# A change to a kernel

A Trainium2 kernel in Tile for eight cores. Each change is traced through the code before it is run; then its result is given, and at the end why.

## The inputs

From the reference program:

~~~python
kernel_name = 'mk_seq_preln_d1_jaxref_r4_6215c9'
~~~

The reference program's inputs, by name, type and shape, before any split over the cores:

~~~text
L0_attn_x: bfloat16 [8, 1024, 256]
L0_attn_in_proj_w: bfloat16 [1024, 256]
L0_attn_conv_w: bfloat16 [512, 512, 4]
L0_attn_conv_b: bfloat16 [512]
L0_attn_dt_w: bfloat16 [512, 512]
L0_attn_dt_b: bfloat16 [512]
L0_attn_A_log: bfloat16 [512, 16]
L0_attn_D: bfloat16 [512]
L0_attn_B_w: bfloat16 [16, 512]
L0_attn_C_w: bfloat16 [16, 512]
L0_attn_out_w: bfloat16 [256, 512]
L0_ffn_gate_w: bfloat16 [8, 256]
L0_ffn_w_gate: bfloat16 [8, 256, 352]
L0_ffn_w_up: bfloat16 [8, 256, 352]
L0_ffn_w_down: bfloat16 [8, 352, 256]
L0_ffn_sw_gate: bfloat16 [256, 352]
L0_ffn_sw_up: bfloat16 [256, 352]
L0_ffn_sw_down: bfloat16 [352, 256]
L0_ffn_shared_gate_w: bfloat16 [1, 256]
~~~

## The kernel

This version passes the check below.

~~~python
from contextlib import ExitStack, nullcontext
from concourse import mybir
from concourse.masks import make_identity
OP = mybir.AluOpType
ACT = mybir.ActivationFunctionType
BF = mybir.dt.bfloat16
F32 = mybir.dt.float32
C8 = ("core_a", "core_b", "hbm")
GROUPS = [list(range(8))]
T, DM, DI, NS = 1024, 256, 512, 16
SIZES = (384, 384, 256)
STARTS = (0, 384, 768)
NCH = len(SIZES)
LM = max(SIZES)
E, I = 8, 352
ITS = [(0, 128), (128, 128), (256, 96)]
EPS_A, EPS_B = 1.078125, 9.275972843170166e-07
EXPM5 = 0.006737946999085467
def input_shard_spec():
    return {"L0_attn_x": (C8, None, None)}
def kernel(tc, ins, outs):
    nc = tc.nc
    V, S, G, PE, SP = nc.vector, nc.scalar, nc.gpsimd, nc.tensor, nc.sync
    g = {k.split("_", 1)[1]: v for k, v in ins.items()}
    x_d = g["attn_x"]
    with ExitStack() as st:
        const = st.enter_context(tc.sbuf_pool(name="const", bufs=1))
        chk = st.enter_context(tc.sbuf_pool(name="chk", bufs=2))
        ring = st.enter_context(tc.sbuf_pool(name="ring", bufs=4))
        wk = st.enter_context(tc.sbuf_pool(name="wk", bufs=2))
        sm = st.enter_context(tc.sbuf_pool(name="sm", bufs=2))
        ident = const.tile([128, 128], BF, name="ident")
        make_identity(nc, ident[:])
        load_cm = tc.sbuf_pool(name="load", bufs=1)
        load = load_cm.__enter__()
        ps0_cm = tc.psum_pool(name="ps0", bufs=8)
        ps0 = ps0_cm.__enter__()
        def pst(shape, dt=F32):
            return ps0.tile(list(shape), dt, name="ps0_t", tag="ps0_t")
        cw = []
        for a in range(4):
            t = load.tile([128, DI * 4], BF, name=f"cw{a}")
            cw.append(t)
        xs = const.tile([128, 8, DM], BF, name="xs")
        def ld_cw(a):
            SP.dma_start(out=cw[a][:], in_=g["attn_conv_w"][a * 128:(a + 1) * 128, :, :].rearrange("o i k -> o (i k)"))
        ld_cw(0)
        SP.dma_start(out=xs[:], in_=x_d[0, :, :].rearrange("(a p) c -> p a c", p=128))
        for a in range(1, 4):
            ld_cw(a)
        ipx = load.tile([128, 4, DM], BF, name="ipx")
        SP.dma_start(out=ipx[:], in_=g["attn_in_proj_w"][0:DI, :].rearrange("(a p) c -> p a c", p=128))
        bcw = load.tile([32, DI], BF, name="bcw")
        SP.dma_start(out=bcw[0:16, :], in_=g["attn_B_w"][:, :])
        SP.dma_start(out=bcw[16:32, :], in_=g["attn_C_w"][:, :])
        dtw = load.tile([128, 4, DI], BF, name="dtw")
        SP.dma_start(out=dtw[:], in_=g["attn_dt_w"][:, :].rearrange("(a p) i -> p a i", p=128))
        alog = load.tile([128, 4, NS], BF, name="alog")
        S.dma_start(out=alog[:], in_=g["attn_A_log"][:, :].rearrange("(a p) n -> p a n", p=128))
        small = load.tile([128, 3, 4], BF, name="small")
        with nc.allow_non_contiguous_dma("per-channel vectors"):
            for k, nm in enumerate(("attn_conv_b", "attn_dt_b", "attn_D")):
                S.dma_start(out=small[:, k, :], in_=g[nm][:].rearrange("(a p) -> p a", p=128))
        ipz = load.tile([128, 4, DM], BF, name="ipz")
        SP.dma_start(out=ipz[:], in_=g["attn_in_proj_w"][DI:2 * DI, :].rearrange("(a p) c -> p a c", p=128))
        ow = load.tile([128, 2, DI], BF, name="ow")
        SP.dma_start(out=ow[:], in_=g["attn_out_w"][:, :].rearrange("(a p) i -> p a i", p=128))
        gw = load.tile([9, DM], BF, name="gw")
        SP.dma_start(out=gw[0:8, :], in_=g["ffn_gate_w"][:, :])
        SP.dma_start(out=gw[8:9, :], in_=g["ffn_shared_gate_w"][:, :])
        mhalf = const.tile([128, 8], F32, name="mhalf")
        V.memset(mhalf[:], -0.5)
        zer = const.tile([1, 512], BF, name="zer")
        V.memset(zer[:], 0.0)
        NBM = LM // 64
        duT = [const.tile([65, NBM, 4, 128], BF, name=f"duT{i}") for i in range(2)]
        Bd = [const.tile([65, NBM, NS, 64], BF, name=f"Bd{i}") for i in range(2)]
        eps = const.tile([1, 2, 512], BF, name="eps")
        V.memset(eps[:, 0, :], EPS_A)
        V.memset(eps[:, 1, :], EPS_B)
        for i in range(2):
            S.dma_start(out=duT[i][64:65, :, :, :].rearrange("p a b c -> p (a b c)").rearrange("p (x y) -> p x y", y=512),
                        in_=eps[:, 0, :].unsqueeze(1).to_broadcast([1, NBM, 512]))
            S.dma_start(out=Bd[i][64:65, :, :, :].rearrange("p a b c -> p (a b c)").rearrange("p (x y) -> p x y", y=512),
                        in_=eps[:, 1, :].unsqueeze(1).to_broadcast([1, 2 * NBM, 512]))
        xnT = const.tile([128, 2, 3 + T], BF, name="xnT")
        V.memset(xnT[:, :, 0:3], 0.0)
        hl = const.tile([128, 4, NS], BF, name="hl")
        zs = const.tile([128, 4, T], BF, name="zs")
        last_act = [None]
        def act(*args, **kw):
            with tc.issue_after(last_act[0]) if last_act[0] is not None else nullcontext():
                i = S.activation(*args, **kw)
            last_act[0] = i.ins if hasattr(i, "ins") else i
        def ln_stats(mv, src):
            stt = sm.tile([128, 6], F32, name="stt")
            V.bn_stats(stt[:], src)
            V.bn_aggr(mv, stt[:])
        def ln_rstd(mv, n):
            rs = sm.tile([128, n], F32, name="rs", padded_shape=[128, 4])
            ve = sm.tile([128, n], F32, name="ve", padded_shape=[128, 4])
            V.tensor_scalar(ve[:], mv[:, 0:n, 1], 1e-5, None, OP.add)
            G.tensor_tensor(rs[:], ve[:], mhalf[:, 0:n], OP.pow)
            return rs
        def ln1(lo, hi, pst):
            mv = sm.tile([128, 4, 2], F32, name="mv")
            for tt in range(lo, hi):
                ln_stats(mv[:, tt - lo, :], xs[:, tt, :])
            rs = ln_rstd(mv, hi - lo)
            for tt in range(lo, hi):
                xn = wk.tile([128, DM], BF, name="xn")
                V.tensor_scalar(xn[:], xs[:, tt, :], mv[:, tt - lo, 0:1], rs[:, tt - lo:tt - lo + 1], OP.subtract, OP.mult)
                pt = pst((128, 2, 128), BF)
                for cc_ in range(2):
                    PE.transpose(pt[:, cc_, :], xn[:, cc_ * 128:(cc_ + 1) * 128], ident[:])
                a = tt * 128 + 3
                S.copy(xnT[:, :, a:a + 128], pt[:])
        cwT = load.tile([128, 4, 4, DI], BF, name="cwT")
        wcv = const.tile([128, 8, DI], BF, name="wcv")
        ln1(0, 3, pst)
        for k in range(4):
            for ib in range(4):
                p0 = pst((128, DI), BF)
                for a in range(4):
                    PE.transpose(p0[:, a * 128:(a + 1) * 128],
                                 cw[a][:].rearrange("o (i k) -> o i k", k=4)[:, ib * 128:(ib + 1) * 128, k], ident[:])
                if (k * 4 + ib) % 2:
                    V.tensor_copy(cwT[:, k, ib, :], p0[:])
                else:
                    S.copy(cwT[:, k, ib, :], p0[:])
        for k in range(4):
            for c in range(2):
                p1 = pst((128, DI))
                for ib in range(4):
                    PE.matmul(p1[:], lhsT=ipx[:, ib, c * 128:(c + 1) * 128], rhs=cwT[:, k, ib, :], start=(ib == 0), stop=(ib == 3))
                if c:
                    V.tensor_copy(wcv[:, c * 4 + k, :], p1[:])
                else:
                    S.copy(wcv[:, c * 4 + k, :], p1[:])
        bcT = const.tile([128, 4, 32], BF, name="bcT")
        p5 = pst((128, 4, 32), BF)
        for ib in range(4):
            PE.transpose(p5[:, ib, :], bcw[:, ib * 128:(ib + 1) * 128], ident[0:32, 0:32])
        V.tensor_copy(bcT[:], p5[:])
        dtT = const.tile([128, 4, DI], BF, name="dtT")
        for ib in range(4):
            p2 = pst((128, DI), BF)
            for a in range(4):
                PE.transpose(p2[:, a * 128:(a + 1) * 128], dtw[:, a, ib * 128:(ib + 1) * 128], ident[:])
            V.tensor_copy(dtT[:, ib, :], p2[:])
        smf = const.tile([128, 3, 4], F32, name="smf")
        V.tensor_copy(smf[:], small[:])
        hdtb = const.tile([128, 4], F32, name="hdtb")
        V.tensor_scalar(hdtb[:], smf[:, 1, :], 0.5, None, OP.mult)
        An = const.tile([128, 4, NS], F32, name="An")
        act(An[:], alog[:], ACT.Exp)
        V.tensor_scalar(An[:], An[:], -1.0, None, OP.mult)
        dD = const.tile([128, 4, 128], BF, name="dD")
        for a in range(4):
            V.tensor_scalar(dD[:, a, :], ident[:], smf[:, 2, a:a + 1], None, OP.mult)
        zT = const.tile([128, 2, DI], BF, name="zT")
        owT = const.tile([128, 4, DM], BF, name="owT")
        gT = const.tile([128, 2, 9], BF, name="gT")
        def late_consts():
            for c in range(2):
                p4 = ps((128, 4, 128), BF)
                for a in range(4):
                    PE.transpose(p4[:, a, :], ipz[:, a, c * 128:(c + 1) * 128], ident[:])
                S.copy(zT[:, c, :], p4[:].rearrange("p a b -> p (a b)"))
            for ib in range(4):
                p4 = ps((128, 2, 128), BF)
                for a in range(2):
                    PE.transpose(p4[:, a, :], ow[:, a, ib * 128:(ib + 1) * 128], ident[:])
                S.copy(owT[:, ib, :], p4[:].rearrange("p a b -> p (a b)"))
            p6 = ps((128, 2, 16), BF)
            for c in range(2):
                PE.transpose(p6[:, c, 0:9], gw[:, c * 128:(c + 1) * 128], ident[0:9, 0:9])
            S.copy(gT[:], p6[:, :, 0:9])
        ps0_cm.__exit__(None, None, None)
        psw = st.enter_context(tc.psum_pool(name="psw", bufs=3, reuse_waits="tile"))
        psb = st.enter_context(tc.psum_pool(name="psb", bufs=2, reuse_waits="tile"))
        psy = st.enter_context(tc.psum_pool(name="psy", bufs=1, reuse_waits="tile"))
        pso = st.enter_context(tc.psum_pool(name="pso", bufs=1, reuse_waits="tile"))
        c_d = nc.dram_tensor("c_scr", [NCH, 16, LM], BF)
        w_d = nc.dram_tensor("w_scr", [NCH, 9, LM], BF)
        def ps(shape, dt=F32):
            return psw.tile(list(shape), dt, name="psw_t", tag="psw_t")
        chunks = [dict() for _ in range(NCH)]
        def phase_a(c):
            d = chunks[c]
            t0, L = STARTS[c], SIZES[c]
            NB = L // 64
            u = chk.tile([128, 4, L], BF, name="u", padded_shape=[128, 4, LM])
            for o in range(4):
                pu = ps((128, L))
                n = 0
                for k in range(4):
                    for cc_ in range(2):
                        PE.matmul(pu[:], lhsT=wcv[:, cc_ * 4 + k, o * 128:(o + 1) * 128], rhs=xnT[:, cc_, t0 + k:t0 + k + L],
                                  start=(n == 0), stop=(n == 7))
                        n += 1
                S.activation(u[:, o, :], pu[:], ACT.Identity, bias=smf[:, 0, o:o + 1])
                yield
            pb = ps((16, L))
            for k in range(4):
                PE.matmul(pb[:], lhsT=bcT[:, k, 16:32], rhs=u[:, k, :], start=(k == 0), stop=(k == 3))
            bcs = wk.tile([16, L], BF, name="bcs", padded_shape=[16, LM])
            S.copy(bcs[:], pb[:])
            SP.dma_start(out=c_d[c, :, 0:L], in_=bcs[:])
            Cb = []
            for q in range(4):
                b = chk.tile([128, 4, L], BF, name=f"cb{q}", padded_shape=[128, 4, LM])
                SP.dma_start(out=b[:], in_=c_d[c, q * 4:q * 4 + 4, 0:L].unsqueeze(0).to_broadcast([128, 4, L]))
                Cb.append(b)
            pbt = ps((64, NB, NS))
            for tb in range(NB):
                for k in range(4):
                    PE.matmul(pbt[:, tb, :], lhsT=u[:, k, tb * 64:(tb + 1) * 64], rhs=bcT[:, k, 0:16], start=(k == 0), stop=(k == 3))
            btk = wk.tile([64, NB, NS], BF, name="btk", padded_shape=[64, NBM, NS])
            V.tensor_copy(btk[:], pbt[:])
            bd = Bd[c % 2]
            yield
            dt = chk.tile([128, 4, L], F32, name="dt", padded_shape=[128, 4, LM])
            dT = duT[c % 2]
            yg = chk.tile([128, 4, L], BF, name="yg", bufs=1, padded_shape=[128, 4, LM])
            d.update(u=u, Cb=Cb, dt=dt, bd=bd, dT=dT, yg=yg)
            def mk_bd(q, eng):
                eng.tensor_tensor(bd[0:64, 0:NB, q * 4:q * 4 + 4, :],
                                  btk[:, :, q * 4:q * 4 + 4].unsqueeze(3).to_broadcast([64, NB, 4, 64]),
                                  ident[0:64, 0:64].unsqueeze(1).unsqueeze(1).to_broadcast([64, NB, 4, 64]), OP.mult)
            for o in range(4):
                pd = ps((128, L))
                for k in range(4):
                    PE.matmul(pd[:], lhsT=dtT[:, k, o * 128:(o + 1) * 128], rhs=u[:, k, :], start=(k == 0), stop=(k == 3))
                th = wk.tile([128, L], F32, name="th", padded_shape=[128, LM])
                S.activation(th[:], pd[:], ACT.Tanh, bias=hdtb[:, o:o + 1], scale=0.5)
                V.tensor_scalar(th[:], th[:], 0.5, 0.5, OP.mult, OP.add)
                V.tensor_scalar(dt[:, o, :], th[:], 1e-4, 1.0, OP.max, OP.min)
                du = wk.tile([128, L], BF, name="du", padded_shape=[128, LM])
                V.tensor_tensor(du[:], dt[:, o, :], u[:, o, :], OP.mult)
                pd = ps((64, NB, 128), BF)
                for tb in range(NB):
                    PE.transpose(pd[:, tb, :], du[:, tb * 64:(tb + 1) * 64], ident[:])
                S.copy(dT[0:64, 0:NB, o, :], pd[:])
                mk_bd(o, V if c == 0 and o < 2 else G)
                yield
        def zgate(lo, hi):
            for o in range(4):
                pz = ps((128, hi - lo))
                for cc_ in range(2):
                    PE.matmul(pz[:], lhsT=zT[:, cc_, o * 128:(o + 1) * 128], rhs=xnT[:, cc_, 3 + lo:3 + hi],
                              start=(cc_ == 0), stop=(cc_ == 1))
                act(zs[:, o, lo:hi], pz[:], ACT.Silu)
        a_t, py_t = {}, {}
        def exps(k):
            c, m = divmod(k, 8)
            if c >= NCH:
                return
            o, q = divmod(m, 2)
            L = SIZES[c]
            a = ring.tile([128, 8, L], BF, name="a", bufs=3, padded_shape=[128, 8, LM])
            for j in range(8):
                act(a[:, j, :], chunks[c]["dt"][:, o, :], ACT.Exp, scale=An[:, o, q * 8 + j:q * 8 + j + 1])
            V.tensor_scalar(a[:], a[:], EXPM5, None, OP.max)
            a_t[k] = a
        def scan_group(c, o, q):
            d = chunks[c]
            L = SIZES[c]
            NB = L // 64
            if q == 0:
                py_t[0] = psy.tile([128, L], F32, name="py", padded_shape=[128, 512])
                PE.matmul(py_t[0][:], lhsT=dD[:, o, :], rhs=d["u"][:, o, :], start=True, stop=False)
            py = py_t[0]
            h = ring.tile([128, 4, L], BF, name="h", bufs=4, padded_shape=[128, 4, LM])
            a = a_t[c * 8 + o * 2 + q // 2]
            for j in range(4):
                n = q * 4 + j
                pb = psb.tile([128, L], F32, name="pb", padded_shape=[128, 512])
                for tb in range(NB):
                    PE.matmul(pb[:, tb * 64:(tb + 1) * 64], lhsT=d["dT"][:, tb, o, :], rhs=d["bd"][:, tb, n, :],
                              start=True, stop=True)
                V.tensor_tensor_scan(h[:, j, :], a[:, n % 8, :], pb[:],
                                     0.0 if c == 0 else hl[:, o, n:n + 1], op0=OP.mult, op1=OP.add)
            if c < NCH - 1:
                V.tensor_copy(hl[:, o, q * 4:q * 4 + 4], h[:, :, L - 1])
            G.tensor_tensor(h[:], h[:], d["Cb"][q][:], OP.mult)
            for j in range(4):
                PE.matmul(py[:], lhsT=ident[:], rhs=h[:, j, :], start=False, stop=(q == 3 and j == 3))
            if q == 3:
                V.tensor_tensor(d["yg"][:, o, :], py[:], zs[:, o, STARTS[c]:STARTS[c] + L], OP.mult)
        def scan(c, extra, nx):
            done = 0
            for k in range(16):
                if k % 2 == 0:
                    exps(c * 8 + k // 2 + 2)
                scan_group(c, k // 4, k % 4)
                want = (k + 1) * nx // 16 if c else (k + 1) * nx // 11
                while done < want:
                    next(extra, None)
                    done += 1
            for _ in extra:
                pass
        def moe(c):
            d = chunks[c]
            L = SIZES[c]
            TT, T0 = L // 128, STARTS[c] // 128
            last = c == NCH - 1
            x1 = bc.tile([128, TT, DM], F32, name="x1", padded_shape=[128, LM // 128, DM])
            x2T = bc.tile([128, 2, L], BF, name="x2T", padded_shape=[128, 2, LM])
            wT = bc.tile([9, L], BF, name="wT", padded_shape=[9, LM])
            mv = sm.tile([128, 4, 2], F32, name="mv")
            for tt in range(TT):
                po = ps((128, DM))
                for k in range(4):
                    PE.matmul(po[:], lhsT=d["yg"][:, k, tt * 128:(tt + 1) * 128], rhs=owT[:, k, :],
                              start=(k == 0), stop=(k == 3))
                V.tensor_tensor(x1[:, tt, :], po[:], xs[:, T0 + tt, :], OP.add)
                ln_stats(mv[:, tt, :], x1[:, tt, :])
                yield
            rs = ln_rstd(mv, TT)
            for tt in range(TT):
                x2 = wk.tile([128, DM], BF, name="x2")
                V.tensor_scalar(x2[:], x1[:, tt, :], mv[:, tt, 0:1], rs[:, tt:tt + 1], OP.subtract, OP.mult)
                pt = ps((128, 2, 128), BF)
                for cc_ in range(2):
                    PE.transpose(pt[:, cc_, :], x2[:, cc_ * 128:(cc_ + 1) * 128], ident[:])
                S.copy(x2T[:, :, tt * 128:(tt + 1) * 128], pt[:])
                yield
            pl = ps((128, TT, 9))
            for tt in range(TT):
                for cc_ in range(2):
                    PE.matmul(pl[:, tt, :], lhsT=x2T[:, cc_, tt * 128:(tt + 1) * 128], rhs=gT[:, cc_, :],
                              start=(cc_ == 0), stop=(cc_ == 1))
            lg = sm.tile([128, TT, 9], F32, name="lg", padded_shape=[128, 4, 9])
            V.tensor_copy(lg[:], pl[:])
            m8 = sm.tile([128, TT, 8], F32, name="m8", padded_shape=[128, 4, 8])
            for tt in range(TT):
                V.max(m8[:, tt, :], lg[:, tt, 0:8])
            lm = sm.tile([128, TT, 8], F32, name="lm", padded_shape=[128, 4, 8])
            V.tensor_tensor(lm[:], lg[:, :, 0:8], m8[:, :, 0:1].to_broadcast([128, TT, 8]), OP.subtract)
            act(lm[:], lm[:], ACT.Exp)
            we = sm.tile([128, TT, 8], F32, name="we", padded_shape=[128, 4, 8])
            V.tensor_tensor(we[:], lg[:, :, 0:8], m8[:, :, 1:2].to_broadcast([128, TT, 8]), OP.is_ge)
            V.tensor_tensor(we[:], we[:], lm[:], OP.mult)
            su = sm.tile([128, TT], F32, name="su", padded_shape=[128, 4])
            V.tensor_reduce(su[:], we[:], mybir.AxisListType.X, OP.add)
            V.reciprocal(su[:], su[:])
            w9 = sm.tile([128, TT, 9], BF, name="w9", padded_shape=[128, 4, 9])
            V.tensor_tensor(w9[:, :, 0:8], we[:], su[:].unsqueeze(2).to_broadcast([128, TT, 8]), OP.mult)
            sg = sm.tile([128, TT], F32, name="sg", padded_shape=[128, 4])
            S.activation(sg[:], lg[:, :, 8], ACT.Tanh, scale=0.5)
            V.tensor_scalar(w9[:, :, 8], sg[:], 0.5, 0.5, OP.mult, OP.add)
            pw = ps((9, TT, 128), BF)
            for tt in range(TT):
                PE.transpose(pw[:, tt, :], w9[:, tt, :], ident[:])
            S.copy(wT[:], pw[:].rearrange("p a b -> p (a b)"))
            SP.dma_start(out=w_d[c, :, 0:L], in_=wT[:])
            wb = bc.tile([128, 9, L], BF, name="wb", padded_shape=[128, 9, LM])
            SP.dma_start(out=wb[:], in_=w_d[c, :, 0:L].unsqueeze(0).to_broadcast([128, 9, L]))
            pos = pso.tile([128, 4, DM], F32, name="pos")
            for i in range((TT + 1) // 2):
                PE.matmul(pos[:, 2 * i:2 * i + 2, :], lhsT=zer[:, 0:128], rhs=zer[:].rearrange("p (a b) -> p a b", a=2),
                          start=True, stop=False, skip_group_check=True)
            yield
            for e0 in range(0, 9, 3):
                sl, wts = {}, {}
                for e in range(e0, e0 + 3):
                    wg = bc.tile([128, 2, I], BF, name="wg", bufs=3)
                    wu = bc.tile([128, 2, I], BF, name="wu", bufs=4)
                    wd = bc.tile([128, 3, DM], BF, name="wd", bufs=4)
                    sg_, su_, sd_ = ((g["ffn_w_gate"][e, :, :], g["ffn_w_up"][e, :, :], g["ffn_w_down"][e, :, :]) if e < 8 else
                                     (g["ffn_sw_gate"][:, :], g["ffn_sw_up"][:, :], g["ffn_sw_down"][:, :]))
                    SP.dma_start(out=wg[:], in_=sg_.rearrange("(c p) i -> p c i", p=128))
                    SP.dma_start(out=wu[:], in_=su_.rearrange("(c p) i -> p c i", p=128))
                    SP.dma_start(out=wd[:, 0:2, :], in_=sd_[0:256, :].rearrange("(k p) h -> p k h", p=128))
                    SP.dma_start(out=wd[0:96, 2, :], in_=sd_[256:352, :])
                    wts[e] = (wu, wd)
                    for it, (o, sz) in enumerate(ITS):
                        pg = ps((128, L))
                        for cc_ in range(2):
                            PE.matmul(pg[0:sz, :], lhsT=wg[:, cc_, o:o + sz], rhs=x2T[:, cc_, :], start=(cc_ == 0), stop=(cc_ == 1))
                        sl[e, it] = bc.tile([128, L], BF, name="sl", bufs=10, padded_shape=[128, LM])
                        act(sl[e, it][0:sz, :], pg[0:sz, :], ACT.Silu)
                yield
                for e in range(e0, e0 + 3):
                    wu, wd = wts[e]
                    xe = bc.tile([128, 2, L], BF, name="xe", bufs=2, padded_shape=[128, 2, LM])
                    V.tensor_tensor(xe[:], x2T[:], wb[:, e, :].unsqueeze(1).to_broadcast([128, 2, L]), OP.mult)
                    for it, (o, sz) in enumerate(ITS):
                        pu = ps((128, L))
                        for cc_ in range(2):
                            PE.matmul(pu[0:sz, :], lhsT=wu[:, cc_, o:o + sz], rhs=xe[:, cc_, :], start=(cc_ == 0), stop=(cc_ == 1))
                        av = bc.tile([128, L], BF, name="av", bufs=2, padded_shape=[128, LM])
                        V.tensor_tensor(av[0:sz, :], sl[e, it][0:sz, :], pu[0:sz, :], OP.mult)
                        for tt in range(TT):
                            PE.matmul(pos[:, tt, :], lhsT=av[0:sz, tt * 128:(tt + 1) * 128], rhs=wd[0:sz, it, :],
                                      start=False, stop=(e == 8 and it == 2), skip_group_check=True)
                        yield
            fin = bc.tile([128, TT, DM], BF, name="fin", padded_shape=[128, LM // 128, DM])
            d["fin"] = fin
            for tt in range(TT):
                V.tensor_tensor(fin[:, tt, :], pos[:, tt, :], x1[:, tt, :], OP.add)
        def send(c):
            TT = SIZES[c] // 128
            for i0 in range(0, TT, 2):
                ix = range(i0, min(TT, i0 + 2))
                got = [bc.tile([128, 8, DM], BF, name="got", bufs=2) for _ in ix]
                with tc.collective(replica_groups=GROUPS, shared_outs=[t_[:] for t_ in got], sems=len(got)) as cc:
                    ks = [cc.remote_dma_broadcast_einops(t_[:], chunks[c]["fin"][:, i, :], remote_sem=sem, repeat="R p f -> S p R f")
                          for t_, i, sem in zip(got, ix, cc.sems)]
                    for t_, k, sem in zip(got, ks, cc.sems):
                        cc.wait_inc(sem, k, acquire=[t_[:]])
                for t_, i in zip(got, ix):
                    t0 = STARTS[c] + i * 128
                    SP.dma_start(out=outs[0][:, t0:t0 + 128, :].rearrange("r p f -> p r f"), in_=t_[:])
        def seq(*gens):
            for x in gens:
                yield from x
        def zstep(lo, hi):
            zgate(lo, (lo + hi) // 2)
            zgate((lo + hi) // 2, hi)
            yield
        for _ in phase_a(0):
            pass
        exps(0)
        exps(1)
        late_consts()
        ln1(3, 6, ps)
        ln1(6, 8, ps)
        load_cm.__exit__(None, None, None)
        bc = st.enter_context(tc.sbuf_pool(name="bc", bufs=1, reuse_waits="tile"))
        zgate(0, SIZES[0])
        scan(0, seq(phase_a(1), zstep(384, 1024)), 11)
        scan(1, seq(phase_a(2), moe(0)), 47)
        send(0)
        scan(2, moe(1), 37)
        send(1)
        for _ in moe(2):
            pass
        send(2)
~~~

## The check

Each version is built for the chip and then run in the instruction-level simulator with its race detector on. The run must end, and the outputs must be finite and agree with the reference within bounds. A version can fail by a data race, a semaphore race, a deadlock, NaN or inf, wrong values, a read of memory that it has not written, or a refusal by the build. The simulator fills memory that was never written with NaN and refuses most reads of bytes that still belong to an earlier tile. Tile gives a tile its slot at its first write; tiles of one tag take their slots in the order in which the code first writes them, while other ready work may be reordered; a deadlock over slots is found when the kernel is built.

## Change 1, to the kernel above

~~~diff
--- before.py
+++ after.py
@@ -70,12 +70,12 @@
         SP.dma_start(out=gw[8:9, :], in_=g["ffn_shared_gate_w"][:, :])
         mhalf = const.tile([128, 8], F32, name="mhalf")
         V.memset(mhalf[:], -0.5)
-        zer = const.tile([1, 512], BF, name="zer")
+        zer = const.tile([1, 128], BF, name="zer")
         V.memset(zer[:], 0.0)
         NBM = LM // 64
         duT = [const.tile([65, NBM, 4, 128], BF, name=f"duT{i}") for i in range(2)]
         Bd = [const.tile([65, NBM, NS, 64], BF, name=f"Bd{i}") for i in range(2)]
-        eps = const.tile([1, 2, 512], BF, name="eps")
+        eps = load.tile([1, 2, 512], BF, name="eps")
         V.memset(eps[:, 0, :], EPS_A)
         V.memset(eps[:, 1, :], EPS_B)
         for i in range(2):
@@ -222,8 +222,7 @@
             yield
             dt = chk.tile([128, 4, L], F32, name="dt", padded_shape=[128, 4, LM])
             dT = duT[c % 2]
-            yg = chk.tile([128, 4, L], BF, name="yg", bufs=1, padded_shape=[128, 4, LM])
-            d.update(u=u, Cb=Cb, dt=dt, bd=bd, dT=dT, yg=yg)
+            d.update(u=u, Cb=Cb, dt=dt, bd=bd, dT=dT)
             def mk_bd(q, eng):
                 eng.tensor_tensor(bd[0:64, 0:NB, q * 4:q * 4 + 4, :],
                                   btk[:, :, q * 4:q * 4 + 4].unsqueeze(3).to_broadcast([64, NB, 4, 64]),
@@ -263,30 +262,42 @@
                 act(a[:, j, :], chunks[c]["dt"][:, o, :], ACT.Exp, scale=An[:, o, q * 8 + j:q * 8 + j + 1])
             V.tensor_scalar(a[:], a[:], EXPM5, None, OP.max)
             a_t[k] = a
+        def raw(i):
+            return i.ins if hasattr(i, "ins") else i
+        h_t, last_b = {}, [None]
         def scan_group(c, o, q):
             d = chunks[c]
             L = SIZES[c]
             NB = L // 64
-            if q == 0:
-                py_t[0] = psy.tile([128, L], F32, name="py", padded_shape=[128, 512])
-                PE.matmul(py_t[0][:], lhsT=dD[:, o, :], rhs=d["u"][:, o, :], start=True, stop=False)
-            py = py_t[0]
-            h = ring.tile([128, 4, L], BF, name="h", bufs=4, padded_shape=[128, 4, LM])
+            h = ring.tile([128, 4, L], BF, name="h", bufs=5, padded_shape=[128, 4, LM])
             a = a_t[c * 8 + o * 2 + q // 2]
             for j in range(4):
                 n = q * 4 + j
-                pb = psb.tile([128, L], F32, name="pb", padded_shape=[128, 512])
-                for tb in range(NB):
-                    PE.matmul(pb[:, tb * 64:(tb + 1) * 64], lhsT=d["dT"][:, tb, o, :], rhs=d["bd"][:, tb, n, :],
-                              start=True, stop=True)
+                with tc.high_priority(offset=400):
+                    pb = psb.tile([128, L], F32, name="pb", padded_shape=[128, 512])
+                    for tb in range(NB):
+                        last_b[0] = raw(PE.matmul(pb[:, tb * 64:(tb + 1) * 64], lhsT=d["dT"][:, tb, o, :], rhs=d["bd"][:, tb, n, :],
+                                                  start=True, stop=True))
                 V.tensor_tensor_scan(h[:, j, :], a[:, n % 8, :], pb[:],
                                      0.0 if c == 0 else hl[:, o, n:n + 1], op0=OP.mult, op1=OP.add)
             if c < NCH - 1:
                 V.tensor_copy(hl[:, o, q * 4:q * 4 + 4], h[:, :, L - 1])
             G.tensor_tensor(h[:], h[:], d["Cb"][q][:], OP.mult)
-            for j in range(4):
-                PE.matmul(py[:], lhsT=ident[:], rhs=h[:, j, :], start=False, stop=(q == 3 and j == 3))
+            h_t[c, o, q] = h
+        def y_group(c, o, q):
+            d = chunks[c]
+            L = SIZES[c]
+            h = h_t.pop((c, o, q))
+            with tc.issue_after(last_b[0]):
+                if q == 0:
+                    py_t[0] = psy.tile([128, L], F32, name="py", padded_shape=[128, 512])
+                    PE.matmul(py_t[0][:], lhsT=dD[:, o, :], rhs=d["u"][:, o, :], start=True, stop=False)
+                py = py_t[0]
+                for j in range(4):
+                    PE.matmul(py[:], lhsT=ident[:], rhs=h[:, j, :], start=False, stop=(q == 3 and j == 3))
             if q == 3:
+                if o == 0:
+                    d["yg"] = chk.tile([128, 4, L], BF, name="yg", bufs=1, padded_shape=[128, 4, LM])
                 V.tensor_tensor(d["yg"][:, o, :], py[:], zs[:, o, STARTS[c]:STARTS[c] + L], OP.mult)
         def scan(c, extra, nx):
             done = 0
@@ -294,7 +305,13 @@
                 if k % 2 == 0:
                     exps(c * 8 + k // 2 + 2)
                 scan_group(c, k // 4, k % 4)
-                want = (k + 1) * nx // 16 if c else (k + 1) * nx // 11
+                g_ = c * 16 + k - 2
+                if g_ >= 0:
+                    y_group(g_ // 16, g_ % 16 // 4, g_ % 4)
+                if c == NCH - 1 and k == 15:
+                    y_group(c, 3, 2)
+                    y_group(c, 3, 3)
+                want = (k + 1) * nx // 11 if c == 0 else max(4, (k - 1) * nx // 14) if k >= 2 else 0
                 while done < want:
                     next(extra, None)
                     done += 1
@@ -359,7 +376,7 @@
             SP.dma_start(out=wb[:], in_=w_d[c, :, 0:L].unsqueeze(0).to_broadcast([128, 9, L]))
             pos = pso.tile([128, 4, DM], F32, name="pos")
             for i in range((TT + 1) // 2):
-                PE.matmul(pos[:, 2 * i:2 * i + 2, :], lhsT=zer[:, 0:128], rhs=zer[:].rearrange("p (a b) -> p a b", a=2),
+                PE.matmul(pos[:, 2 * i:2 * i + 2, :], lhsT=zer[:], rhs=wcv[0:1, 0, :].rearrange("p (a b) -> p a b", a=2),
                           start=True, stop=False, skip_group_check=True)
             yield
             for e0 in range(0, 9, 3):
@@ -416,6 +433,10 @@
         def seq(*gens):
             for x in gens:
                 yield from x
+        def take(gen, n):
+            for _ in range(n):
+                next(gen)
+                yield
         def zstep(lo, hi):
             zgate(lo, (lo + hi) // 2)
             zgate((lo + hi) // 2, hi)
@@ -431,7 +452,8 @@
         bc = st.enter_context(tc.sbuf_pool(name="bc", bufs=1, reuse_waits="tile"))
         zgate(0, SIZES[0])
         scan(0, seq(phase_a(1), zstep(384, 1024)), 11)
-        scan(1, seq(phase_a(2), moe(0)), 47)
+        m0 = moe(0)
+        scan(1, seq(take(m0, 3), phase_a(2), m0), 47)
         send(0)
         scan(2, moe(1), 37)
         send(1)
~~~

### Trace

1. Hunks in order.
 - `zer` shrinks from [1, 512] to [1, 128]. `eps` moves from `const` to `load`.
 - `phase_a` no longer makes `yg`.
 - `scan_group` loses its `py` matmuls and the `yg` product. `h` goes from 4 to 5 buffers. The `pb` matmuls go under `tc.high_priority(offset=400)`, and the last is kept in `last_b[0]`.
 - New `y_group` issues the `py` matmuls under `tc.issue_after(last_b[0])`, makes `yg` at o == 0, q == 3, and multiplies.
 - `scan` calls `y_group` two groups late and has a new `want`.
 - The opening matmul of `pos` reads `wcv[0:1, 0, :]`.
 - `take` and `m0` put three steps of `moe(0)` before `phase_a(2)`.

2. `pos` opener: does it still give zero? The operands are `lhsT=zer[:]`, [1, 128], and `rhs=wcv[0:1, 0, :]` viewed as [1, 2, 256]; K = 1, M = 128, N = 512 fp32, exactly one bank. `wcv[:, 0, :]` is written at c = 0, k = 0 by `S.copy(wcv[:, c * 4 + k, :], p1[:])` before `ps0` closes. The values are finite weight products, so 0 times them is 0. Both operands are bf16 in SBUF starting at partition 0. It closes.

3. `eps` in `load`: can `bc` overwrite it while the fills read it? Its readers are the four `S.dma_start` broadcasts into row 64 of `duT` and `Bd`. They are traced before `load_cm.__exit__`, and `bc` opens over that space with `reuse_waits="tile"`, so a tile there waits for the accesses of the old one. Row 64 is not written later: the later writes are `dT[0:64, ...]` and `bd[0:64, ...]`. Closed by the release of the tile.

4. Space, in bytes per partition.
 - `const`: 256 + 4096 + 32 + 256 + 12288 + 24576 + 4108 + 128 + 8192 + 8192 + 256 + 4096 + 48 + 16 + 256 + 1024 + 2048 + 2048 + 36 = 71952; with rounding to 32, 72032.
 - `chk`: 6144 + 24576 + 12288 + 3072 = 46080.
 - `ring`: `a` 3 × 6144 = 18432, `h` 5 × 3072 = 15360, together 33792.
 - `wk`: 2 × 4288 = 8576. `sm`: 2 × 832 = 1664.
 - `bc`: 3072 + 1536 + 768 + 6912 + 4224 + 5632 + 6144 + 7680 + 3072 + 1536 + 1536 + 8192 = 50304.
 - Sum: 212448.
 The Trainium skill's SBUF page gives about 208 KiB usable, so about 400 remain. The passing code needs 256 less (3072 for `h` against 768 + 2048 saved). The `load` stage is 46752 with `eps`, below `bc`. It fits, narrowly.

5. `yg`, one buffer: is the old chunk read before the new one is first written, and does it exist when `moe` asks for it?
 - In `scan(1)`, g_ = 16 + k − 2. At k = 0 it is 14, y(0,3,2); at k = 1 it is 15, y(0,3,3), so `yg` of chunk 0 is complete in code. `want` is 0 for k < 2.
 - At k = 2, `max(4, 47 // 14)` = 4. Three nexts run `moe(0)` for tt = 0, 1, 2, which are all the reads of `d["yg"]`; the fourth enters `phase_a(2)`.
 - At k = 5, g_ = 19 is y(1,0,3), which makes the new `yg`. The reads stand before it.
 - In `scan(2)`, y(1,3,3) comes at k = 1; at k = 2, `max(4, 2)` = 4 nexts run the three reads of `moe(1)`; the new tile comes at k = 5. The two extra calls at k = 15 finish y(2,3,3), and `moe(2)` follows.
 The floor of 4 is what secures this, and it does so in both chunks.

6. Counts in `scan(1)`: `moe(0)` yields 3 + 3 + 1 + 30 = 37 and `phase_a` yields 9, together 46; `want` at k = 15 is 14 × 47 // 14 = 47. `phase_a(2)` is spent after 12 nexts. At k = 12, `exps(16)` reads `dt` of chunk 2; by k = 11, `want` is 10 × 47 // 14 = 33. Ready. In `scan(0)`, `want` is still k + 1.

7. Does a late `y_group` meet reused buffers?
 - `u` of chunk 0 is last read by y(0,3,0), g_ = 12, at k = 14 of `scan(0)`; its slot goes to `u` of chunk 2 in `scan(1)`. Earlier in code.
 - `duT[0]` and `Bd[0]` are read only by `scan_group`, all of chunk 0 before `phase_a(2)`.
 - `zs` for chunk 1 is filled by `zstep` during `scan(0)`.
 - `h_t.pop` finds every key: each group is stored two calls earlier, and the last two are popped at the end.

8. Slots and a cycle: can y(k), tied behind the last B matmul of group k + 2, block that matmul?
 - B(k+2) needs `pb` slots, freed by the scans into h(k+2).
 - h(k+2) takes the slot of h(k−3), freed by y(k−3).
 - y(k−3) is tied only behind B(k−1), which is earlier.
 - Three `h` tiles are live against five slots.
 - `py`, one buffer: the next o's first write waits on the `yg` product of the preceding o, which stands before it.
 - At a chunk's start y(0,3,2) sits behind B(1,0,0), whose `dT` and `bd` come from `phase_a(1)`, finished in `scan(0)`. `yg` of chunk 1 waits on `po` matmuls which wait on y(0,3,3), behind B(1,0,1).
 - The ScalarE chain is in code order; its first `moe(0)` member comes well after those steps.
 Every added edge, and every slot wait traced above, points backward in code, so no cycle forms. High priority reorders ready work without adding an edge.

9. Does hoisting the B matmuls harm accumulation or collide? `pb` has `psb`'s 2 banks, `py` one, `pos` two (4096 bytes), `psw` three: eight in all. The open `py` group lies alone in its bank. The Trainium skill's PSUM page says `first_mm` clears only the bank of its output, so a `pb` start cannot clear `py`'s bits. The dD start and the identity adds write one tile on one engine and keep order. `h` is written by the scans, then by GpSimd, then read by PE, with tracked dependencies; the `hl` copy reads `h` before the GpSimd multiply, also tracked.

10. Weighing: no step reached a failure. The riskiest access is the first write of the one-buffer `yg` against `moe`'s reads, closed by `max(4, ...)` at k = 2 against creation at k = 5. The remaining doubt is the roughly 400 bytes of space. The forecast is a pass.

Verdict before the run: it passes the check (chance of passing: 87 in 100).

### Result

The version passed the check.

## Why change 1 passed

A near version read memory that it had not written, or went out of bounds:

~~~text
concourse.bass_interp.WorkerFailure: Worker process crashed during simulation: 1 (exit code 1), 2 (exit code 1), 3 (exit code 1), 4 (exit code 1), 5 (exit code 1), 6 (exit code 1), 7 (exit code 1), 8 (exit code 1)
Worker 1 raised RuntimeError: Attempt to read data for sbuf tensor yg_1044 (id: 102) accessed memory that's potentially conflicting with
- yg_492 (line 225, id: 58)
(The other workers' errors are in this exception's `raised`, and on stderr.)
~~~

From that version to this one:

~~~diff
--- before.py
+++ after.py
@@ -223,6 +223,5 @@
             dt = chk.tile([128, 4, L], F32, name="dt", padded_shape=[128, 4, LM])
             dT = duT[c % 2]
-            yg = chk.tile([128, 4, L], BF, name="yg", bufs=1, padded_shape=[128, 4, LM])
-            d.update(u=u, Cb=Cb, dt=dt, bd=bd, dT=dT, yg=yg)
+            d.update(u=u, Cb=Cb, dt=dt, bd=bd, dT=dT)
             def mk_bd(q, eng):
                 eng.tensor_tensor(bd[0:64, 0:NB, q * 4:q * 4 + 4, :],
@@ -298,4 +297,6 @@
                     PE.matmul(py[:], lhsT=ident[:], rhs=h[:, j, :], start=False, stop=(q == 3 and j == 3))
             if q == 3:
+                if o == 0:
+                    d["yg"] = chk.tile([128, 4, L], BF, name="yg", bufs=1, padded_shape=[128, 4, LM])
                 V.tensor_tensor(d["yg"][:, o, :], py[:], zs[:, o, STARTS[c]:STARTS[c] + L], OP.mult)
         def scan(c, extra, nx):
@@ -311,5 +312,5 @@
                     y_group(c, 3, 2)
                     y_group(c, 3, 3)
-                want = (k + 1) * nx // 16 if c else (k + 1) * nx // 11
+                want = (k + 1) * nx // 11 if c == 0 else max(4, (k - 1) * nx // 14) if k >= 2 else 0
                 while done < want:
                     next(extra, None)
@@ -433,4 +434,8 @@
             for x in gens:
                 yield from x
+        def take(gen, n):
+            for _ in range(n):
+                next(gen)
+                yield
         def zstep(lo, hi):
             zgate(lo, (lo + hi) // 2)
@@ -448,5 +453,6 @@
         zgate(0, SIZES[0])
         scan(0, seq(phase_a(1), zstep(384, 1024)), 11)
-        scan(1, seq(phase_a(2), moe(0)), 47)
+        m0 = moe(0)
+        scan(1, seq(take(m0, 3), phase_a(2), m0), 47)
         send(0)
         scan(2, moe(1), 37)
~~~

The place that could break is `moe` reading `d["yg"]`, because `y_group` now runs two groups after its scan. In `scan(2, moe(1), 37)`, y(1,3,2) comes at k = 0 and y(1,3,3), which writes `yg[:, 3, :]` of chunk 1, at k = 1. The line `max(4, (k - 1) * nx // 14) if k >= 2 else 0` takes no step of `moe(1)` before k = 2, so every slice is written first in code.

The near version had `(k + 1) * nx // 16`, which is 2 at k = 0. Two steps of `moe(1)` were traced there, and their `po` matmuls read slice 3 before its only write. Tile cannot order a read behind a write that comes later in the code. The bytes still belonged to the previous tile of the single slot, which fits "yg_1044 ... potentially conflicting with yg_492". The message does not name the reading instruction, but `moe(1)` is the only reader that stands in code before a write of its `yg`, so the tiles are those of chunks 1 and 0. The deciding rule is the check's refusal of bytes of an earlier tile.

With the new `want` alone, `moe(0)`'s reads would stay behind `phase_a(2)` at nexts 10 to 12, but at later trips; the last two would fall at k = 5, in code after y(1,0,3), which makes the new `yg` (not run). `take(m0, 3)` puts those reads at k = 2.

On a chip. No chip run of this version is shown, and a pass in the simulator leaves that open.

The trace in hindsight. The forecast was right. Step 5 decided it: y(1,3,3) at k = 1, "`want` is 0 for k < 2", and the reads at k = 2, before the new tile at k = 5.

Step 5 is false in "The floor of 4 is what secures this", and step 10 repeats it. Without the floor `scan(1)` still takes 47 // 14 = 3 nexts at k = 2, all three reads, and `scan(2)` takes 2 at k = 2 and 5 by k = 3. The reads still precede k = 5. The zero below k = 2 and `take(m0, 3)` secure it.

The sums of step 4 recount to 212448 with about 400 left; the pass settles that doubt and the deadlock question of step 8.

To carry over. When a producer is deferred by some groups in a software pipeline, recount at which trip its last slice is written and at which trip the interleaved consumer first reads. With a one-buffer tile, also check that the last old read precedes the next first write.
